# A change to a kernel

A Trainium2 kernel in raw Bass. Each change is traced through the code before it is run; then its result is given, and at the end why.

## The inputs

The reference program's inputs, by name, type and shape:

~~~text
L0_attn_hidden_states: float32 [2, 512, 512]
L0_attn_Wq: float32 [512, 4096]
L0_attn_bq: float32 [4096]
L0_attn_Wk: float32 [512, 4096]
L0_attn_bk: float32 [4096]
L0_attn_Wv: float32 [512, 4096]
L0_attn_bv: float32 [4096]
L0_attn_Wo: float32 [4096, 512]
L0_attn_bo: float32 [512]
L0_attn_gq: float32 [4096]
L0_attn_gk: float32 [4096]
L0_ffn_W_base: float32 [512, 512]
L0_ffn_b_base: float32 [512]
L0_ffn_W_gate: float32 [8, 512]
L0_ffn_W_thr: float32 [1, 512]
L0_ffn_b_thr: float32 [1]
L0_ffn_A: float32 [8, 16, 512]
L0_ffn_B: float32 [8, 512, 16]
~~~

## The kernel

This version passes the check below. Parts that the changes do not touch are left out, as marked.

~~~python
from contextlib import ExitStack
import concourse.bass as bass
from concourse import mybir
F32 = mybir.dt.float32
F32R = mybir.dt.float32r
F16 = mybir.dt.float16
ALU = mybir.AluOpType
ACT = mybir.ActivationFunctionType
AX = mybir.AxisListType
P = 128
def build(nc, x, w_qk, w_vo, tables, bo, w_base, w_in, b_t, b_base, b_thr, out):
    NT = x.shape[0]
    D = x.shape[2]
    C = D // P
    HEADS = w_qk.shape[0]
    INNER = HEADS * P
    PAIRS = HEADS // 2
    TB = NT // 2
    S = TB * P
# ... lines 20 to 27 left out
    BY_BATCH = [(par, g) for b in range(2) for par in range(2) for g in (2 * b, 2 * b + 1)]
    vo_top_scratch = nc.dram_tensor("vo_top_scratch", [2, P], F32, kind="Internal").ap()
    qk_top_scratch = nc.dram_tensor("qk_top_scratch", [HEADS, P, 2], F32, kind="Internal").ap()
    q_k_scratch = nc.dram_tensor("q_k_scratch", [HEADS, 2, P, 2, S], F32, kind="Internal").ap()
    with ExitStack() as ctx:
        def sb(name, shape, dt=F32, stack=ctx):
            return stack.enter_context(nc.sbuf_tensor(name, shape, dt))
        def sem(name):
            return ctx.enter_context(nc.semaphore(name))
        ps = ctx.enter_context(nc.psum_tensor("ps", [P, 8, 512], F32))
        SCORE, YB, VB, OB = 0, 4, 6, 7
        X_UP, W_UP, QK_UP, P_UP = 2.0 ** 10, 2.0 ** 14, 2.0 ** 9, 2.0 ** 14
        V_DOWN = 2.0 ** 15 / (D * W_UP * X_UP)
        Q_DOWN = 2.0 ** 14 / (D * W_UP * X_UP)
        O_DOWN = 0.5 / P_UP
        B_UP = W_UP * X_UP * V_DOWN * 0.5 / W_UP
        LEAST = 1e-20
        X = (0, 1, 2, 3, 2, 3, 6, 7)
        Z = ((4, 5, 6, 7), (7, 2, 3, 6))
        HIDDEN = (2, 0)
        BASE = ((0, 1, 4, 5), (4, 5, 6, 7))
        HW = (6, 2)
# ... lines 50 to 77 left out
        least_q = sb("least_q", [P, HEADS])
        b_abs = sb("b_abs", [P, 2])
        gain_top = sb("gain_top", [P, 2])
        gain_diag = sb("gain_diag", [P, 2, HEADS])
        gain_down = sb("gain_down", [P, HEADS])
# ... lines 83 to 94 stand in the diff
        tops_v = sb("tops_v", [P, P])
        tops_o = sb("tops_o", [P, P])
# ... lines 97 to 101 left out
        o_down = sb("o_down", [P, 1])
        y_down = sb("y_down", [P, 1])
# ... lines 104 to 111 stand in the diff
            q_s = sb("q_s", [P, 2, TOK], F32, a_only)
            u_stage = sb("u_stage", [P, 2, 2 * D], F32, a_only)
        with ExitStack() as b_only:
            vh = sb("vh", [P, NT, 2 * P], F16, b_only)
# ... lines 116 to 121 left out
        otl = sb("otl", [P, 2, TOK], F16)
        o_t = sb("o_t", [P, 2, S])
        z = sb("z", [P, TB, S])
        hw_hi = sb("hw_hi", [P, 2, S], F32R)
# ... lines 126 to 139 stand in the diff
            return ap.bitcast(F16).rearrange("p (w n) -> p w n", w=2)
        wb_stage = rms_row[:, :, :].rearrange("p w n -> p (w n)").rearrange("p (c n) -> p c n", c=C)
        in_stage = wo_stage[:, :, :].rearrange("p h n -> p (h n)")[:, 0:w_in.shape[1]]
# ... lines 143 to 157 left out
        var_ready = sem("var_ready")
        rstd_ready = sem("rstd_ready")
        x_normed = [sem("x_normed0"), sem("x_normed1")]
        x_turned = sem("x_turned")
        xh_ready = sem("xh_ready")
        xl_ready = sem("xl_ready")
        wa_loaded = [sem(f"wa_loaded{slot}") for slot in range(4)]
        wa_hi_ready = sem("wa_hi_ready")
        wa_lo_ready = sem("wa_lo_ready")
        qk_product = sem("qk_product")
# ... lines 168 to 174 stand in the diff
        rms_row_ready = sem("rms_row_ready")
        y_set = sem("y_set")
# ... lines 177 to 196 left out
        v_top_ready = sem("v_top_ready")
        v_top_stored = sem("v_top_stored")
        v_tops_loaded = sem("v_tops_loaded")
# ... lines 200 to 210 left out
        u_loaded = [sem("u_loaded0"), sem("u_loaded1")]
        u_top_ready = sem("u_top_ready")
        u_begun = sem("u_begun")
        q_s_ready = sem("q_s_ready")
        q_hi_ready = sem("q_hi_ready")
        q_lo_ready = sem("q_lo_ready")
        k_out_ready = sem("k_out_ready")
# ... lines 218 to 226 left out
        q_b_ready = sem("q_b_ready")
# ... lines 228 to 233 stand in the diff
        gain_step = sem("gain_step")
# ... lines 235 to 241 left out
        vl_ready = sem("vl_ready")
# ... lines 243 to 274 left out
        def _(sp):
            def load_wa(h, slot):
                return sp.dma_start(wa_stage[:, slot], w_qk[bass.ds(h, 1)].rearrange(
                    "a p w c n -> p (a w) c n")).then_inc(wa_loaded[slot], 16)
# ... lines 279 to 282 left out
            load_wa(1, 1)
            for t in range(TB, NT):
                sp.dma_start(y[:, t, :], x[t]).then_inc(x_loaded[t], 16)
            load_wa(2, 2)
# ... lines 287 to 293 stand in the diff
                             qk_top[:, par, :]).then_inc(qk_top_stored, 16)
            def load_tops(h, par):
                sp.wait_ge(qk_top_stored, 16 * (h - 1))
                sp.sem_inc(u_begun, 1)
                sp.wait_ge(qk_most_ready, h - 1)
                sp.dma_start(qk_tops[:, par], qk_top_scratch[bass.ds(h, 1)].broadcast_to(
                    [P, P, 2])).then_inc(qk_tops_loaded, 16)
            def load_unit(u, slot, read):
# ... lines 302 to 350 stand in the diff
            sp.wait_ge(o_top_ready, 1)
# ... lines 352 to 359 stand in the diff
            sp.dma_start(tops_o[:, :], vo_top_scratch[1:2].broadcast_to([P, P])).then_inc(o_tops_loaded, 16)
            for s in range(2, 4):
# ... lines 362 to 370 stand in the diff
                    if s == 1:
                        sp.wait_ge(wo_lo_ready, 2 * p + 2)
                        sp.dma_start(wo_stage[:, :, :], w_vo[bass.ds(p + PAIRS + 1, 1)].rearrange(
                            "a p (h n) -> p (a h) n", h=2)).then_inc(wo_loaded, 16)
                    if s == 3 and weights:
                        sp.wait_ge(wv_lo_ready, 2 * p + 4)
                        sp.dma_start(wv_stage[:, :, :], w_vo[bass.ds(p + 2, 1)].rearrange(
                            "a p (c n) -> p (a c) n", c=C)).then_inc(wv_loaded, 16)
                sp.wait_ge(high_ready, 4 * n + 4)
                sp.sem_inc(turn_begun, 1)
                if not (first and s < 2):
                    sp.wait_ge(o_product, n - 1)
                    sp.sem_inc(turn_begun, 1)
# ... lines 384 to 386 left out
                sp.sem_inc(turn_begun, 1)
                sp.dma_start_transpose(pair_k[:, s % 2, 1].rearrange("p i k q -> p (i k) q"),
# ... lines 389 to 398 stand in the diff
            for s in range(4):
                step(PAIRS - 2, s, weights=False)
# ... lines 401 to 405 left out
            sp.dma_start(in_stage, w_in).then_inc(ffn_loaded, 16)
# ... lines 407 to 420 left out
        def _(pool):
# ... lines 422 to 435 left out
            for w in range(2):
                pool.memset(acc[:, w, :], 0.0).then_inc(acc_ready, 2)
            for t in range(0, NT, 2):
                ln_roots(0, t, 2)
            def low_q(par, b, count):
                pool.wait_ge(q_hi_ready, count)
                pool.tensor_tensor(pair(qk_out[:, par, b, 1, :])[:, 1, :], q_s[:, par, b * S:(b + 1) * S],
                                   pair(qk_out[:, par, b, 1, :])[:, 0, :], ALU.subtract).then_inc(q_lo_ready, 1)
            def phase_a(i, first=False):
# ... lines 445 to 451 stand in the diff
                        low_q(par, 1, 2 * h + 2)
                    pool.wait_ge(acc_ready, 2 * h + 4)
                    for w in range(2):
                        pool.wait_ge(sq_ready, 5 + 2 * par + w if first else 4 * h + 3 + w)
                        pool.tensor_tensor(acc[:, w, :], acc[:, w, :], squares[:, par, w, :],
                                           ALU.add).then_inc(acc_ready, 1)
            def split_weights(hi_ready, lo_ready, count, lo, stage, hi, up, done):
                pool.wait_ge(hi_ready, count)
# ... lines 460 to 580 left out
                    add_ffn(TB)
# ... lines 582 to 592 stand in the diff
                    act.activation(y[:, t, :], y[:, t, :], ACT.Identity, bias=nmr[:, 0, t:t + 1],
                                   scale=rstd[:, 0, t:t + 1]).then_inc(x_normed[0], 1)
            def high_x(b):
                for t in range(TB * b, TB * b + TB):
                    act.wait_ge(x_turned, t + 1)
                    act.activation(xh[:, :, t * P:(t + 1) * P],
                                   ps[:, X[t], :].rearrange("p (c n) -> p c n", c=C), ACT.Copy,
                                   scale=X_UP).then_inc(xh_ready, 1)
# ... lines 601 to 653 stand in the diff
            def split_wo(pair, slot, h):
                act.activation(wo_hi[:, slot, h, :], wo_stage[:, h, :], ACT.Copy,
                               scale=o_up[:, :]).then_inc(wo_hi_ready, 1)
            with act.Fori(1, PAIRS // 2 - 1) as i:
                for o in range(-2, 2):
                    phase_a(i, o)
            for o in range(-2, 2):
                phase_a(PAIRS // 2 - 1, o)
# ... lines 662 to 681 stand in the diff
                               ACT.Copy, scale=V_DOWN).then_inc(vh_ready, 1)
            def high_k(s, m):
                act.wait_ge(qk_scaled, m + 1)
                act.activation(k_hi[:, s % 2, :], qk_in[:, s, 0, :], ACT.Copy).then_inc(qk_hi_ready, 1)
            def spread(b, bank):
# ... lines 687 to 694 stand in the diff
            act.wait_ge(o_up_ready, 1)
            split_wo(0, 0, 0)
            split_wo(0, 0, 1)
            def evacuate_o(h, s, n):
                act.wait_ge(o_product, n + 1)
                act.sem_inc(o_begun, 1)
                act.activation(o_t[:, s % 2, :], ps[:, OB, :], ACT.Identity, bias=tab[:, 4, bass.ds(h, 1)],
                               scale=O_DOWN).then_inc(o_t_ready, 1)
            def last_output(s, n, bank):
                sl, b = s % 2, s // 2
                act.wait_ge(o_product, n + 1)
                act.activation(ps[:, bank, :], ps[:, bank, :], ACT.Identity,
                               bias=tab[:, 4, HEADS - 2 + sl:HEADS - 1 + sl], scale=O_DOWN).then_inc(o_t_ready, 1)
# ... lines 708 to 735 left out
            def first_steps():
# ... lines 737 to 751 left out
                output(0, 2)
# ... lines 753 to 759 stand in the diff
                def one():
                    act.wait_ge(wo_loaded, 16 * pair + 16)
                    if used is not None:
                        act.sem_inc(o_begun, 1)
# ... lines 764 to 845 left out
        def _(pe):
            def three(outp, lhs, rhs, first, last):
                pe.matmul(outp, lhs[0], rhs[0], start=first, stop=False)
                pe.matmul(outp, lhs[0], rhs[1], start=False, stop=False)
                return pe.matmul(outp, lhs[1], rhs[0], start=False, stop=last)
# ... lines 851 to 864 left out
            def turn_x(b):
                for t in range(TB * b, TB * b + TB):
                    pe.wait_ge(x_normed[t % 2], t // 2 + 1)
# ... lines 868 to 878 stand in the diff
            largest_sums(0)
            pe.wait_ge(xl_ready, TB)
            for pos, (par, g) in enumerate(BY_BATCH):
                if pos < 4:
                    pe.wait_ge(wa_lo_ready, pos + 1)
                if pos == 3:
                    pe.wait_ge(exp_scale_ready, 3)
# ... lines 886 to 904 stand in the diff
                    for c in range(C):
                        ins = three(ps[:, bank, 2 * P * k:2 * P * (k + 1)], (xh[:, c, cols], xl[:, c, cols]),
                                    (wv_hi[:, slot, c], wv_lo[:, slot, c]), c == 0, c == C - 1)
                ins.then_inc(v_product, 1)
            def column_sums(b, bank):
                for w in range(2):
                    for t in range(TB):
                        col = NT * b + TB * w + t
                        tok = slice((TB * b + t) * P, (TB * b + t + 1) * P)
                        ins = pe.matmul(ps[:, bank, col:col + 1], acc[:, w, tok], ones[:, 0:1],
                                        start=True, stop=True)
                ins.then_inc(col_sums, 1)
            def spread(b, bank):
                pe.wait_ge(rms_ready, b + 1)
                for k in range(TB):
                    col = NT * b + TB + k
                    ins = pe.matmul(ps[:, bank, k * P:(k + 1) * P], rms[:, col:col + 1].broadcast_to([P, P]),
                                    ident[:, :], start=True, stop=True)
                ins.then_inc(rms_spread, 1)
# ... lines 924 to 930 stand in the diff
                if pos == 6:
                    spread(0, 4)
# ... lines 933 to 941 stand in the diff
                for h in range(2):
                    ins = three(ps[:, bank, :], (oth[:, h, cols], otl[:, h, cols]),
                                (wo_hi[:, slot, h, :], wo_lo[:, slot, h, :]), h == 0, h == 1)
                ins.then_inc(y_product, 1)
            def scores(n, s, first=False):
                sl = s % 2
                queries = pair(qk_in[:, s, 1, :])
                for i in range(TB):
                    if not first:
                        pe.wait_ge(low_ready, 4 * n - 3 + i)
                    rows = slice(i * P, (i + 1) * P)
# ... lines 953 to 962 left out
            def rows(p, s, par, n, wait=True):
                pair, slot = (p, par) if s == 3 else (p - 1, 1 - par)
# ... lines 965 to 970 left out
            def values(p, s, par, n):
                pair, slot = (p + 1, 1 - par) if s == 3 else (p, par)
                pe.wait_ge(wv_lo_ready, 2 * pair + 2)
                pe.wait_ge(vl_ready, n + 1)
                v_item(slot, 2 * ((s + 1) % 4), VB)
            def step(p, s, par):
                n = 4 * p + s
                pe.wait_ge(qk_lo_ready, n + 1)
                scores(n, s)
                values(p, s, par, n)
                rows(p, s, par, n)
# ... lines 982 to 1002 stand in the diff
                step(1, s, 1)
            with pe.Fori(1, PAIRS // 2 - 1) as i:
# ... lines 1005 to 1093 left out
        def _(dve):
# ... lines 1095 to 1127 left out
            def largest_qk(h, par, slot, count, first=False):
                dve.wait_ge(wa_loaded[slot], count)
                dve.tensor_reduce(qk_top[:, par, :], wa_stage[:, slot].rearrange("p w c n -> p w (c n)"), AX.X,
                                  ALU.max, apply_absolute_value=True).then_inc(qk_top_raw if first else qk_top_ready, 1)
# ... lines 1132 to 1140 left out
            def inverses_up(h, par):
                dve.wait_ge(qk_down_ready, 2 * h + 2)
                dve.reciprocal(qk_up[:, par, :], qk_down[:, par, :]).then_inc(qk_up_ready, 1)
            def query_bias(h, par):
                dve.wait_ge(qk_up_ready, h + 1)
                dve.sem_inc(col_begun, 1)
                dve.tensor_scalar(q_b[:, par:par + 1], tab[:, 0, bass.ds(h, 1)], qk_up[:, par, 0:1], X_UP * Q_DOWN,
                                  ALU.mult, ALU.mult).then_inc(q_b_ready, 1)
            def key_columns(h, par):
                dve.tensor_scalar(k_b[:, par:par + 1], tab[:, 1, bass.ds(h, 1)], qk_up[:, par, 1:2], X_UP,
                                  ALU.mult, ALU.mult).then_inc(k_cols_ready, 1)
                dve.tensor_scalar(k_g[:, par:par + 1], tab[:, 3, bass.ds(h, 1)], qk_down[:, par, 1:2], None,
                                  ALU.mult).then_inc(k_cols_ready, 1)
                dve.tensor_scalar(exp_scale[:, bass.ds(h, 1)], exp_scale[:, bass.ds(h, 1)], qk_down[:, par, 0:1],
                                  None, ALU.mult).then_inc(k_cols_ready, 1)
            def first_factors(h):
                dve.wait_ge(qk_top_summed, h + 1)
                for w in range(2):
                    dve.tensor_scalar(qk_down[:, h, w:w + 1], ps[:, 5, 2 * h + w:2 * h + w + 1], LEAST, 1.0 / W_UP,
# ... lines 1160 to 1183 stand in the diff
                dve.tensor_tensor(tab[:, 3, :], tab[:, 2, :], tab[:, 3, :], ALU.mult).then_inc(gain_step, 1)
            def gain_tops():
                dve.wait_ge(gain_turned, 1)
                dve.tensor_reduce(gain_top[0:HEADS, :], ps[0:HEADS, 6, 0:2 * P].rearrange("p (w n) -> p w n", w=2),
                                  AX.X, ALU.max, apply_absolute_value=True).then_inc(gain_step, 1)
# ... lines 1189 to 1221 left out
            def low_x(tiles):
                for t in tiles:
                    dve.wait_ge(xh_ready, t + 1)
                    cols = slice(t * P, (t + 1) * P)
                    dve.scalar_tensor_tensor(out=xl[:, :, cols],
                                             in0=ps[:, X[t], :].rearrange("p (c n) -> p c n", c=C),
                                             scalar=X_UP, in1=xh[:, :, cols], op0=ALU.mult,
                                             op1=ALU.subtract).then_inc(xl_ready, 1)
# ... lines 1230 to 1239 left out
            largest_of_first(0)
            offsets(0, 2, 2)
# ... lines 1242 to 1251 stand in the diff
            with_bias(1)
# ... lines 1253 to 1259 stand in the diff
            offsets(0, 4, 2)
# ... lines 1261 to 1263 left out
            largest_qk(2, 0, 2, 16)
            low_x(range(TB, NT))
# ... lines 1266 to 1290 stand in the diff
            def value_factors():
                dve.wait_ge(v_tops_loaded, 16)
                dve.tensor_reduce(most_v[:, :], tops_v[:, :], AX.X, ALU.max).then_inc(v_most_ready, 1)
# ... lines 1294 to 1299 left out
            def value_biases():
                dve.tensor_scalar(tab[:, 4, :], tab[:, 4, :], v_up[:, :], B_UP,
                                  ALU.mult, ALU.mult).then_inc(v_bias_ready, 1)
# ... lines 1303 to 1306 left out
            def out_factors():
                dve.wait_ge(o_tops_loaded, 16)
                dve.tensor_reduce(most_o[:, :], tops_o[:, :], AX.X, ALU.max).then_inc(o_most_ready, 1)
                dve.wait_ge(o_most_ready, 1)
                dve.tensor_scalar(o_down[:, :], most_o[:, :], LEAST, 1.0 / W_UP,
                                  ALU.max, ALU.mult).then_inc(o_down_ready, 1)
                dve.wait_ge(o_down_ready, 1)
# ... lines 1314 to 1346 stand in the diff
                dve.tensor_scalar(sq_eps[:, cols], ps[:, bank, cols], 1.0 / (INNER * X_UP * X_UP), RMS_EPS,
                                  ALU.mult, ALU.add).then_inc(var_ready, 1)
# ... lines 1349 to 1356 left out
            def low_wo(h):
                dve.wait_ge(wo_hi_ready, h + 1)
# ... lines 1359 to 1389 stand in the diff
            def add_y(count, tile, bank):
                dve.wait_ge(y_product, count)
                return dve.scalar_tensor_tensor(out=y[:, tile, :], in0=ps[:, bank, :], scalar=y_down[:, :],
# ... lines 1393 to 1419 left out
                                         op1=ALU.subtract).then_inc(low_ready, 1)
# ... lines 1421 to 1443 stand in the diff
                step(1, s, 1)
            with dve.Fori(1, PAIRS // 2 - 1) as i:
# ... lines 1446 to 1586 left out
def kernel(L0_attn_hidden_states, L0_attn_Wq, L0_attn_bq, L0_attn_Wk, L0_attn_bk, L0_attn_Wv, L0_attn_bv,
# ... lines 1588 to 1593 left out
    D, C = x.shape[-1], x.shape[-1] // P
# ... lines 1595 to 1630 left out
~~~

## The check

Each version is built for the chip and then run in the instruction-level simulator with its race detector on. The run must end, and the outputs must be finite and agree with the reference within bounds. A version can fail by a data race, a semaphore race, a deadlock, NaN or inf, wrong values, a read of memory that it has not written, or a refusal by the build. The simulator fills memory that was never written with NaN and refuses most reads of bytes that still belong to an earlier tile.

## Change 1, to the kernel above

~~~diff
--- before.py
+++ after.py
@@ -83,12 +83,12 @@
         gain_up = sb("gain_up", [P, HEADS])
         qk_top = sb("qk_top", [P, 2, 2])
         qk_tops = sb("qk_tops", [P, 2, P, 2])
-        qk_most = sb("qk_most", [P, 2, 2])
-        qk_up = sb("qk_up", [P, 2, 2])
-        qk_down = sb("qk_down", [P, 2, 2])
-        q_b = sb("q_b", [P, 2])
-        k_b = sb("k_b", [P, 2])
-        k_g = sb("k_g", [P, 2])
+        qk_most = sb("qk_most", [P, 4, 2])
+        qk_up = sb("qk_up", [P, 4, 2])
+        qk_down = sb("qk_down", [P, 4, 2])
+        q_b = sb("q_b", [P, 4])
+        k_b = sb("k_b", [P, 4])
+        k_g = sb("k_g", [P, 4])
         vo_top = sb("vo_top", [P, 1 + 2 * PAIRS])
         top_v = sb("top_v", [P, 1])
         top_o = sb("top_o", [P, 1])
@@ -104,8 +104,8 @@
         sb("step_to_128", [P, 32])
         with ExitStack() as a_only:
             wa_stage = sb("wa_stage", [P, 4, 2, C, P], F32, a_only)
-            wa_hi = sb("wa_hi", [P, 2, 2, C, P], F16, a_only)
-            wa_lo = sb("wa_lo", [P, 2, 2, C, P], F16, a_only)
+            wa_hi = sb("wa_hi", [P, 4, 2, C, P], F16, a_only)
+            wa_lo = sb("wa_lo", [P, 4, 2, C, P], F16, a_only)
             squares = sb("squares", [P, 2, 2, TOK], F32, a_only)
             acc = sb("acc", [P, 2, TOK], F32, a_only)
             qk_out = sb("qk_out", [P, 2, 2, 2, S], F32, a_only)
@@ -126,14 +126,15 @@
         hw_lo = sb("hw_lo", [P, 2, S], F32R)
         wb_hi = sb("wb_hi", [P, C, D], F32R)[:, :, :]
         wb_lo = sb("wb_lo", [P, C, D], F32R)[:, :, :]
+        in_hi = sb("in_hi", [P, w_in.shape[1]], F32R)[:, :]
+        in_lo = sb("in_lo", [P, w_in.shape[1]], F32R)[:, :]
+        sb("step_to_128_again", [P, 10])
         wo_hi = sb("wo_hi", [P, 2, 2, D], F16)
         wo_lo = sb("wo_lo", [P, 2, 2, D], F16)
         qk_in = sb("qk_in", [P, 4, 2, S])
         k_hi = sb("k_hi", [P, 2, S], F16)
         k_lo = sb("k_lo", [P, 2, S], F16)
         rms_row = sb("rms_row", [P, 2, TOK])
-        in_hi = sb("in_hi", [P, w_in.shape[1]], F32R)[:, :]
-        in_lo = sb("in_lo", [P, w_in.shape[1]], F32R)[:, :]
         def factors(b):
             return rms_row[:, 0, b * S:(b + 1) * S]
         def pair(ap):
@@ -168,7 +169,7 @@
         bias_ready = sem("bias_ready")
         sq_ready = sem("sq_ready")
         acc_ready = sem("acc_ready")
-        stored = [sem("stored0"), sem("stored1")]
+        stored = [[sem(f"stored{par}_{b}") for b in range(2)] for par in range(2)]
         col_sums = sem("col_sums")
         rms_ready = sem("rms_ready")
         rms_spread = sem("rms_spread")
@@ -228,6 +229,7 @@
         k_cols_ready = sem("k_cols_ready")
         col_begun = sem("col_begun")
         b_abs_ready = sem("b_abs_ready")
+        pe_begun = sem("pe_begun")
         exp_begun = sem("exp_begun")
         qk_top_raw = sem("qk_top_raw")
         gain_turned = sem("gain_turned")
@@ -287,7 +289,8 @@
             load_wa(3, 3)
             sp.dma_start(wv_stage[:, :, :].rearrange("p c n -> p (c n)"), w_vo[0]).then_inc(wv_loaded, 16)
             sp.dma_start(wo_stage[:, :, :].rearrange("p h n -> p (h n)"), w_vo[PAIRS]).then_inc(wo_loaded, 16)
-            sp.dma_start(u_stage[:, 0, :], w_vo[0]).then_inc(u_loaded[0], 16)
+            for u in range(2):
+                sp.dma_start(u_stage[:, u, :], w_vo[u]).then_inc(u_loaded[u], 16)
             def store_tops(h, par):
                 sp.wait_ge(qk_top_ready, h + 1)
                 sp.dma_start(qk_top_scratch[bass.ds(h, 1)].rearrange("a p w -> p (a w)"),
@@ -302,49 +305,59 @@
                 sp.wait_ge(u_top_ready, read)
                 sp.dma_start(u_stage[:, slot, :], w_vo[bass.ds(u, 1)].rearrange(
                     "a p n -> p (a n)")).then_inc(u_loaded[slot], 16)
-            def store_qk(h, par, count):
+            def store_qk(h, par, b, count):
                 sp.wait_ge(k_out_ready, count)
                 sp.sem_inc(u_begun, 1)
                 sp.wait_ge(q_lo_ready, count)
-                sp.dma_start(q_k_scratch[bass.ds(h, 1)].rearrange("a b p w n -> p (a b) (w n)"),
-                             qk_out[:, par].rearrange("p b w n -> p b (w n)")).then_inc(stored[par], 16)
-            def phase_a(i, o, last=False):
+                sp.dma_start(q_k_scratch[bass.ds(h, 1), b].rearrange("a p w n -> p (a w) n"),
+                             qk_out[:, par, b]).then_inc(stored[par][b], 16)
+            def phase_a(i, o, weights=True, tops=True, top=True, unit=True):
                 h, par = 4 * i + o, o % 2
-                if not last or o < 0:
-                    sp.wait_ge(wa_lo_ready, 2 * h + 2)
-                    load_wa(h + 4, o % 4)
-                if last:
-                    load_unit(29 + 2 * o, 1, 29 + 2 * o)
-                else:
-                    load_unit(h - 1, 1 - par, h - 1)
-                load_tops(h + 2, par)
-                if not last or o < 1:
-                    store_tops(h + 3, 1 - par)
-                if last and o < 1:
-                    load_unit(30 + 2 * o, 0, 30 + 2 * o)
-                store_qk(h, par, 2 * h + 2)
+                if weights:
+                    sp.wait_ge(wa_lo_ready, 2 * h + 4)
+                    load_wa(h + 5, (o + 1) % 4)
+                if unit:
+                    load_unit(h + 3, 1 - par, h + 3)
+                if tops:
+                    load_tops(h + 3, 1 - par)
+                if top:
+                    store_tops(h + 4, par)
+                store_qk(h, par, 0, 2 * h + 1)
+                store_qk(h, par, 1, 2 * h + 2)
+            sp.wait_ge(wa_lo_ready, 2)
+            load_wa(4, 0)
+            sp.wait_ge(wa_lo_ready, 4)
+            load_wa(5, 1)
             store_tops(2, 0)
             load_tops(2, 0)
-            sp.wait_ge(wa_lo_ready, 2)
-            load_wa(4, 0)
             store_tops(3, 1)
+            load_unit(2, 0, 2)
+            load_unit(3, 1, 3)
             load_tops(3, 1)
-            sp.wait_ge(wa_lo_ready, 4)
-            load_wa(5, 1)
-            store_qk(0, 0, 3)
+            sp.wait_ge(x_turned, NT)
+            for t in range(NT):
+                sp.dma_start(y[:, t, :], bo).then_inc(y_set, 16)
+            store_qk(0, 0, 0, 1)
+            store_qk(1, 1, 0, 2)
+            sp.wait_ge(wa_lo_ready, 6)
+            load_wa(6, 2)
             store_tops(4, 0)
-            store_qk(1, 1, 4)
+            load_tops(4, 0)
+            store_qk(0, 0, 1, 3)
+            store_tops(5, 1)
+            load_unit(4, 0, 4)
+            store_qk(1, 1, 1, 4)
             with sp.Fori(1, PAIRS // 2 - 1) as i:
                 for o in range(-2, 2):
                     phase_a(i, o)
-            for o in range(-2, 2):
-                phase_a(PAIRS // 2 - 1, o, last=True)
-                if o == -2:
-                    sp.wait_ge(v_top_ready, 1)
-                    sp.dma_start(vo_top_scratch[0], top_v[:, :]).then_inc(v_top_stored, 16)
-                if o == -1:
-                    sp.wait_ge(v_top_stored, 16)
-                    sp.dma_start(tops_v[:, :], vo_top_scratch[0:1].broadcast_to([P, P])).then_inc(v_tops_loaded, 16)
+            phase_a(PAIRS // 2 - 1, -2)
+            phase_a(PAIRS // 2 - 1, -1, weights=False)
+            sp.wait_ge(v_top_ready, 1)
+            sp.dma_start(vo_top_scratch[0], top_v[:, :]).then_inc(v_top_stored, 16)
+            phase_a(PAIRS // 2 - 1, 0, weights=False, top=False)
+            sp.wait_ge(v_top_stored, 16)
+            sp.dma_start(tops_v[:, :], vo_top_scratch[0:1].broadcast_to([P, P])).then_inc(v_tops_loaded, 16)
+            phase_a(PAIRS // 2 - 1, 1, weights=False, top=False, tops=False, unit=False)
             def load_qk(pair, s):
                 src = q_k_scratch[bass.ds(2 * pair + s % 2, 1), s // 2:s // 2 + 1]
                 sp.dma_start(qk_in[:, s], src.rearrange("a b p w n -> p (a b w) n")).then_inc(qk_loaded[s], 16)
@@ -352,8 +365,9 @@
             sp.dma_start(vo_top_scratch[1], top_o[:, :]).then_inc(o_top_stored, 16)
             sp.wait_ge(wv_lo_ready, 2)
             sp.dma_start(wv_stage[:, :, :].rearrange("p c n -> p (c n)"), w_vo[1]).then_inc(wv_loaded, 16)
-            sp.wait_ge(stored[0], 16)
-            sp.wait_ge(stored[1], 16)
+            for par in range(2):
+                for b in range(2):
+                    sp.wait_ge(stored[par][b], 16)
             for s in range(2):
                 load_qk(0, s)
             sp.wait_ge(o_top_stored, 16)
@@ -362,9 +376,6 @@
                 load_qk(0, s)
             def step(p, s, first=False, weights=True, more=True):
                 n = 4 * p + s
-                if first:
-                    for t in range(2 * s, 2 * s + 2):
-                        sp.dma_start(y[:, t, :], bo).then_inc(y_set, 16)
                 if more:
                     sp.wait_ge(scores_ready, 4 * n + 4)
                     load_qk(p + 1, s)
@@ -389,10 +400,10 @@
                                        pair_q[:, 1].rearrange("p i k -> p (i k)")).then_inc(low_turned, 16)
             for s in range(4):
                 step(0, s, first=True)
-                if s < 2:
-                    store_qk(HEADS - 2 + s, s, 2 * HEADS - 1 + s)
-            sp.wait_ge(stored[0], 16 * PAIRS)
-            sp.wait_ge(stored[1], 16 * PAIRS)
+                store_qk(HEADS - 2 + s % 2, s % 2, s // 2, 2 * HEADS - 3 + s)
+            for par in range(2):
+                for b in range(2):
+                    sp.wait_ge(stored[par][b], 16 * PAIRS)
             with sp.Fori(1, PAIRS - 2) as p:
                 for s in range(4):
                     step(p, s)
@@ -445,7 +456,9 @@
                 for par in range(2):
                     h = 2 * i + par
                     if first:
-                        low_q(par, 0, par + 1)
+                        if par == 0:
+                            low_q(0, 0, 1)
+                            low_q(1, 0, 2)
                         low_q(par, 1, par + 3)
                     else:
                         low_q(par, 0, 2 * h + 1)
@@ -582,11 +595,11 @@
             add_ffn(TB + 2)
         @block.scalar
         def _(act):
-            def high_wa(h, par, slot):
+            def high_wa(h, slot):
                 act.wait_ge(qk_up_ready, h + 1)
                 for w in range(2):
-                    act.activation(wa_hi[:, par, w], wa_stage[:, slot, w], ACT.Copy,
-                                   scale=qk_up[:, par, w:w + 1]).then_inc(wa_hi_ready, 1)
+                    act.activation(wa_hi[:, slot, w], wa_stage[:, slot, w], ACT.Copy,
+                                   scale=qk_up[:, slot, w:w + 1]).then_inc(wa_hi_ready, 1)
             def norm_x(*tiles):
                 for t in tiles:
                     act.wait_ge(nmr_ready, t // 2 + 1)
@@ -601,53 +614,56 @@
             norm_x(0)
             norm_x(2)
             high_x(0)
-            high_wa(0, 0, 0)
-            high_wa(1, 1, 1)
-            norm_x(4, 6)
+            high_wa(0, 0)
+            high_wa(1, 1)
+            norm_x(4)
+            norm_x(6)
+            high_x(1)
             act.wait_ge(tab_loaded, 16)
             def bias_columns(h, par):
                 act.activation(q_k_bias[:, par, :], tab[:, 0:2, bass.ds(h, 1)].rearrange(
                     "p w a -> p (w a)"), ACT.Copy, scale=X_UP).then_inc(bias_ready, 1)
-            def square(par, g, count):
+            def square(par, g, slot, count):
                 w, b = g % 2, g // 2
                 act.wait_ge(qk_product, count)
                 act.activation(squares[:, par, w, b * S:(b + 1) * S], ps[:, 4 * par + g, :],
                                ACT.Square, bias=q_k_bias[:, par, w:w + 1],
-                               scale=qk_down[:, par, w:w + 1]).then_inc(sq_ready, 1)
-            def query(par, g):
+                               scale=qk_down[:, slot, w:w + 1]).then_inc(sq_ready, 1)
+            def query(par, g, slot):
                 b = g // 2
                 act.activation(q_s[:, par, b * S:(b + 1) * S], ps[:, 4 * par + g, :], ACT.Identity,
-                               bias=q_b[:, par:par + 1], scale=Q_DOWN).then_inc(q_s_ready, 1)
+                               bias=q_b[:, slot:slot + 1], scale=Q_DOWN).then_inc(q_s_ready, 1)
                 act.activation(pair(qk_out[:, par, b, 1, :])[:, 0, :], ps[:, 4 * par + g, :], ACT.Identity,
-                               bias=q_b[:, par:par + 1], scale=Q_DOWN).then_inc(q_hi_ready, 1)
-            def item(par, g, count):
-                square(par, g, count)
+                               bias=q_b[:, slot:slot + 1], scale=Q_DOWN).then_inc(q_hi_ready, 1)
+            def item(par, g, slot, count):
+                square(par, g, slot, count)
                 if g % 2 == 0:
-                    query(par, g)
+                    query(par, g, slot)
             bias_columns(0, 0)
             bias_columns(1, 1)
             act.wait_ge(bias_ready, 2)
             for pos, (par, g) in enumerate(BY_BATCH):
                 if pos == 0 or pos == 2:
                     act.wait_ge(q_b_ready, par + 1)
-                item(par, g, pos + 1)
-                if pos == 2:
-                    high_x(1)
+                item(par, g, par, pos + 1)
+                if pos == 3:
+                    high_wa(2, 2)
                 if pos == 5:
-                    high_wa(2, 0, 2)
+                    high_wa(3, 3)
             def phase_a(i, o):
                 h, par = 4 * i + o, o % 2
-                high_wa(h + 1, 1 - par, (o + 1) % 4)
+                high_wa(h + 2, (o + 2) % 4)
                 bias_columns(h, par)
                 act.wait_ge(bias_ready, h + 1)
                 act.wait_ge(acc_ready, 2 * h + 2)
                 act.sem_inc(exp_begun, 1)
                 act.wait_ge(q_b_ready, h + 1)
-                act.sem_inc(exp_begun, 1)
-                act.wait_ge(stored[par], 16 * (2 * i + o // 2))
-                act.sem_inc(exp_begun, 1)
                 for g in range(4):
-                    item(par, g, 4 * h + g + 1)
+                    if g % 2 == 0:
+                        act.sem_inc(exp_begun, 1)
+                        act.wait_ge(stored[par][g // 2], 16 * (2 * i + o // 2))
+                        act.sem_inc(exp_begun, 1)
+                    item(par, g, o % 4, 4 * h + g + 1)
             def split_wv(pair, slot, c):
                 act.activation(wv_hi[:, slot, c:c + 2, :], wv_stage[:, c:c + 2, :],
                                ACT.Copy, scale=v_up[:, :]).then_inc(wv_hi_ready, 1)
@@ -662,20 +678,21 @@
             act.wait_ge(v_up_ready, 1)
             split_wv(0, 0, 0)
             split_wv(0, 0, 2)
-            high_wa(HEADS - 1, 1, 3)
             for pos, (par, g) in enumerate(BY_BATCH[0:6]):
                 if pos == 0 or pos == 2:
                     act.wait_ge(acc_ready, 2 * HEADS - 2 + pos)
                     act.wait_ge(q_b_ready, HEADS - 1 + par)
-                    act.wait_ge(stored[par], 16 * (PAIRS - 1))
                     bias_columns(HEADS - 2 + par, par)
                     act.wait_ge(bias_ready, HEADS - 1 + par)
-                item(par, g, 8 * (PAIRS - 1) + pos + 1)
+                if pos % 2 == 0:
+                    act.wait_ge(stored[par][g // 2], 16 * (PAIRS - 1))
+                item(par, g, 2 + par, 8 * (PAIRS - 1) + pos + 1)
                 if pos == 3:
                     act.wait_ge(wv_loaded, 32)
                     split_wv(1, 1, 0)
                     split_wv(1, 1, 2)
-            square(*BY_BATCH[6], 8 * PAIRS - 1)
+            act.wait_ge(stored[1][1], 16 * (PAIRS - 1))
+            square(*BY_BATCH[6], 3, 8 * PAIRS - 1)
             def evacuate_v(item, tile, bank):
                 act.wait_ge(v_product, item)
                 act.activation(vh[:, tile:tile + 2, :], ps[:, bank, :].rearrange("p (t n) -> p t n", t=2),
@@ -687,8 +704,8 @@
                 act.wait_ge(rms_spread, b + 1)
                 act.activation(factors(b), ps[:, bank, :], ACT.Copy, scale=QK_UP).then_inc(rms_row_ready, 1)
             spread(0, 4)
-            query(*BY_BATCH[6])
-            square(*BY_BATCH[7], 8 * PAIRS)
+            query(*BY_BATCH[6], 3)
+            square(*BY_BATCH[7], 3, 8 * PAIRS)
             high_k(0, 0)
             evacuate_v(1, 0, VB)
             high_k(1, 1)
@@ -753,7 +770,7 @@
                 high_k(0, 4)
                 for i in range(TB):
                     high_halves(2, 0, i)
-                evacuate_v(4, 6, VB)
+                evacuate_v(4, 6, YB + 1)
                 wo_part(1, 1, 0, None)()
                 step(0, 3, 0, wo_part(1, 1, 1, None))
             def wo_part(pair, slot, h, used):
@@ -868,11 +885,11 @@
                     for c in range(C):
                         ins = pe.transpose(ps[:, X[t], c * P:(c + 1) * P], y[:, t, c * P:(c + 1) * P], ident[:, :])
                     ins.then_inc(x_turned, 1)
-            def q_or_k(par, g):
+            def q_or_k(par, g, slot):
                 w, b = g % 2, g // 2
                 cols = slice(b * S, (b + 1) * S)
                 for c in range(C):
-                    ins = three(ps[:, 4 * par + g, :], (wa_hi[:, par, w, c], wa_lo[:, par, w, c]),
+                    ins = three(ps[:, 4 * par + g, :], (wa_hi[:, slot, w, c], wa_lo[:, slot, w, c]),
                                 (xh[:, c, cols], xl[:, c, cols]), c == 0, c == C - 1)
                 ins.then_inc(qk_product, 1)
             turn_x(0)
@@ -886,19 +903,22 @@
                     turn_x(1)
                 if pos == 4:
                     pe.wait_ge(xl_ready, NT)
-                q_or_k(par, g)
+                q_or_k(par, g, par)
                 if pos == 0:
                     largest_sums(1)
                     turn_tables()
                 if pos == 1:
                     spread_tops()
-            def phase_a(i):
-                for par in range(2):
-                    pe.wait_ge(wa_lo_ready, 4 * i + 2 * par + 2)
-                    for g in range(4):
-                        q_or_k(par, g)
-            with pe.Fori(1, PAIRS - 1) as i:
-                phase_a(i)
+            def phase_a(i, o):
+                h, par = 4 * i + o, o % 2
+                pe.wait_ge(wa_lo_ready, 2 * h + 2)
+                pe.sem_inc(pe_begun, 1)
+                pe.wait_ge(k_out_ready, 2 * h - 2)
+                for g in range(4):
+                    q_or_k(par, g, o % 4)
+            with pe.Fori(1, PAIRS // 2) as i:
+                for o in range(-2, 2):
+                    phase_a(i, o)
             def v_item(slot, tile, bank):
                 for k in range(2):
                     cols = slice((tile + k) * P, (tile + k + 1) * P)
@@ -924,7 +944,8 @@
             for pos, (par, g) in enumerate(BY_BATCH):
                 if pos == 0 or pos == 2:
                     pe.wait_ge(wa_lo_ready, 2 * (HEADS - 1 + par))
-                q_or_k(par, g)
+                    pe.wait_ge(k_out_ready, 2 * (HEADS - 3 + par))
+                q_or_k(par, g, 2 + par)
                 if pos == 4:
                     pe.wait_ge(acc_ready, 2 * HEADS + 4)
                     column_sums(0, 0)
@@ -933,9 +954,7 @@
             pe.wait_ge(q_hi_ready, 2 * HEADS)
             pe.wait_ge(wv_lo_ready, 2)
             v_item(0, 0, VB)
-            pe.wait_ge(acc_ready, 2 * HEADS + 8)
-            pe.wait_ge(k_out_ready, 2 * HEADS)
-            column_sums(1, YB + 1)
+            pe.wait_ge(k_out_ready, 2 * HEADS - 1)
             pe.wait_ge(var_ready, 5)
             def y_item(slot, tile, bank):
                 cols = slice(tile * P, (tile + 1) * P)
@@ -982,21 +1001,26 @@
                 attend(n - 1, (s - 1) % 2, (s - 1) % 4 // 2)
             pe.wait_ge(qk_lo_ready, 1)
             scores(0, 0, first=True)
+            pe.wait_ge(acc_ready, 2 * HEADS + 8)
+            pe.wait_ge(k_out_ready, 2 * HEADS)
+            column_sums(1, YB + 1)
             v_item(0, 2, OB)
             spread(1, YB)
             pe.wait_ge(qk_lo_ready, 2)
             scores(1, 1)
             values(0, 1, 0, 1)
+            pe.wait_ge(var_ready, 6)
+            v_item(0, 6, YB + 1)
             pe.wait_ge(qk_lo_ready, 3)
             scores(2, 2)
             attend(0, 0, 0)
-            values(0, 2, 0, 2)
             pe.wait_ge(otl_ready, 1)
             attend(1, 1, 0)
             pe.wait_ge(qk_lo_ready, 4)
             scores(3, 3)
             values(0, 3, 0, 3)
             pe.wait_ge(rms_row_ready, 2)
+            pe.wait_ge(vl_ready, 4)
             rows(0, 3, 0, 3, wait=False)
             attend(2, 0, 1)
             for s in range(4):
@@ -1160,24 +1184,24 @@
                                       ALU.max, ALU.mult).then_inc(qk_down_ready, 1)
                 dve.sem_inc(qk_most_ready, 1)
                 inverses_up(h, h)
-            def next_factors(h, par):
+            def next_factors(h, par, slot):
                 dve.wait_ge(qk_tops_loaded, 16 * (h - 1))
-                dve.tensor_reduce(qk_most[:, par, :], qk_tops[:, par].rearrange("p q w -> p w q"), AX.X,
+                dve.tensor_reduce(qk_most[:, slot, :], qk_tops[:, par].rearrange("p q w -> p w q"), AX.X,
                                   ALU.max).then_inc(qk_most_ready, 1)
                 dve.wait_ge(qk_most_ready, h + 1)
                 dve.sem_inc(col_begun, 1)
-                dve.tensor_scalar(qk_down[:, par, 0:1], qk_most[:, par, 0:1], least_q[:, bass.ds(h, 1)], 1.0 / W_UP,
+                dve.tensor_scalar(qk_down[:, slot, 0:1], qk_most[:, slot, 0:1], least_q[:, bass.ds(h, 1)], 1.0 / W_UP,
                                   ALU.max, ALU.mult).then_inc(qk_down_ready, 1)
-                dve.tensor_scalar(qk_down[:, par, 1:2], qk_most[:, par, 1:2], LEAST, 1.0 / W_UP,
+                dve.tensor_scalar(qk_down[:, slot, 1:2], qk_most[:, slot, 1:2], LEAST, 1.0 / W_UP,
                                   ALU.max, ALU.mult).then_inc(qk_down_ready, 1)
-                inverses_up(h, par)
-                query_bias(h, par)
-                key_columns(h, par)
-            def low_wa(h, par, slot):
+                inverses_up(h, slot)
+                query_bias(h, slot)
+                key_columns(h, slot)
+            def low_wa(h, slot):
                 for w in range(2):
                     dve.wait_ge(wa_hi_ready, 2 * h + w + 1)
-                    dve.scalar_tensor_tensor(out=wa_lo[:, par, w], in0=wa_stage[:, slot, w], scalar=qk_up[:, par, w:w + 1],
-                                             in1=wa_hi[:, par, w], op0=ALU.mult,
+                    dve.scalar_tensor_tensor(out=wa_lo[:, slot, w], in0=wa_stage[:, slot, w],
+                                             scalar=qk_up[:, slot, w:w + 1], in1=wa_hi[:, slot, w], op0=ALU.mult,
                                              op1=ALU.subtract).then_inc(wa_lo_ready, 1)
             def gain_products():
                 dve.wait_ge(tab_loaded, 16)
@@ -1242,10 +1266,10 @@
             normed(3)
             largest_of_first(1)
             with_bias(0)
-            low_x((0,))
+            low_x((0, 1, 2))
             first_factors(0)
-            low_x((1, 2, 3))
-            low_wa(0, 0, 0)
+            low_x((3,))
+            low_wa(0, 0)
             query_bias(0, 0)
             gain_products()
             largest_qk(1, 1, 1, 16, first=True)
@@ -1253,7 +1277,7 @@
             x_moments(4)
             first_factors(1)
             gain_tops()
-            low_wa(1, 1, 1)
+            low_wa(1, 1)
             query_bias(1, 1)
             read_tops()
             x_moments(6)
@@ -1266,25 +1290,32 @@
             scale_tables()
             key_columns(0, 0)
             key_columns(1, 1)
-            def store_k(par, b, h, count):
+            def store_k(par, b, slot, count):
                 dve.wait_ge(sq_ready, count)
                 dve.tensor_scalar(qk_out[:, par, b, 0, :], ps[:, 4 * par + 2 * b + 1, :],
-                                  k_b[:, par:par + 1], k_g[:, par:par + 1],
+                                  k_b[:, slot:slot + 1], k_g[:, slot:slot + 1],
                                   ALU.add, ALU.mult).then_inc(k_out_ready, 1)
-            dve.wait_ge(k_cols_ready, 6)
-            store_k(0, 0, 0, 2)
-            largest_qk(3, 1, 3, 16)
-            store_k(1, 0, 1, 4)
-            store_k(0, 1, 0, 6)
-            next_factors(2, 0)
-            store_k(1, 1, 1, 8)
-            low_wa(2, 0, 2)
-            largest_qk(4, 0, 0, 32)
             def largest_of_unit(u, slot, count):
                 dve.wait_ge(u_loaded[slot], count)
                 dve.sem_inc(col_begun, 1)
                 dve.tensor_reduce(vo_top[:, bass.ds(u + 1, 1)], u_stage[:, slot, :], AX.X, ALU.max,
                                   apply_absolute_value=True).then_inc(u_top_ready, 1)
+            dve.wait_ge(k_cols_ready, 6)
+            store_k(0, 0, 0, 2)
+            largest_of_unit(0, 0, 16)
+            largest_qk(3, 1, 3, 16)
+            largest_of_unit(1, 1, 16)
+            store_k(1, 0, 1, 4)
+            next_factors(2, 0, 2)
+            largest_qk(4, 0, 0, 32)
+            low_wa(2, 2)
+            largest_of_unit(2, 0, 32)
+            store_k(0, 1, 0, 6)
+            next_factors(3, 1, 3)
+            largest_qk(5, 1, 1, 32)
+            low_wa(3, 3)
+            largest_of_unit(3, 1, 32)
+            store_k(1, 1, 1, 8)
             def largest_value():
                 dve.wait_ge(u_top_ready, 1 + PAIRS)
                 dve.tensor_reduce(top_v[:, :], vo_top[:, 0:1 + PAIRS], AX.X, ALU.max).then_inc(v_top_ready, 1)
@@ -1314,33 +1345,30 @@
                 dve.reciprocal(o_up[:, :], o_down[:, :]).then_inc(o_up_ready, 1)
                 dve.tensor_scalar(y_down[:, :], o_down[:, :], v_down[:, :], 1.0 / B_UP,
                                   ALU.mult, ALU.mult).then_inc(y_down_ready, 1)
-            def phase_a(i, o, last=False):
+            def phase_a(i, o, top=True):
                 h, par = 4 * i + o, o % 2
-                if last and o == -2:
-                    largest_value()
-                next_factors(h + 1, 1 - par)
-                if last and o == 0:
-                    value_factors()
-                    value_biases()
-                if not last or o < 1:
-                    largest_qk(h + 3, 1 - par, (o + 3) % 4, 16 * (i + (o + 3) // 4 + 1))
-                low_wa(h + 1, 1 - par, (o + 1) % 4)
-                dve.wait_ge(stored[par], 16 * (2 * i + o // 2))
-                dve.sem_inc(col_begun, 1)
+                next_factors(h + 2, par, (o + 2) % 4)
+                if top:
+                    largest_qk(h + 4, par, o % 4, 16 * (i + (o + 4) // 4 + 1))
+                low_wa(h + 2, (o + 2) % 4)
                 dve.wait_ge(k_cols_ready, 3 * h + 3)
-                if last:
-                    largest_of_unit(28 + 2 * o, 0, 16 * (15 + o))
-                store_k(par, 0, h, 4 * h + 2)
-                if last:
-                    largest_of_unit(29 + 2 * o, 1, 16 * (15 + o))
-                else:
-                    largest_of_unit(h - 2, par, 16 * (2 * i + o // 2))
-                store_k(par, 1, h, 4 * h + 4)
+                for b in range(2):
+                    dve.sem_inc(col_begun, 1)
+                    dve.wait_ge(stored[par][b], 16 * (2 * i + o // 2))
+                    dve.sem_inc(col_begun, 1)
+                    store_k(par, b, o % 4, 4 * h + 2 * b + 2)
+                    if b == 0:
+                        largest_of_unit(h + 2, par, 16 * (2 * i + o // 2 + 2))
             with dve.Fori(1, PAIRS // 2 - 1) as i:
                 for o in range(-2, 2):
                     phase_a(i, o)
-            for o in range(-2, 2):
-                phase_a(PAIRS // 2 - 1, o, last=True)
+            largest_value()
+            phase_a(PAIRS // 2 - 1, -2)
+            phase_a(PAIRS // 2 - 1, -1)
+            phase_a(PAIRS // 2 - 1, 0, top=False)
+            value_factors()
+            value_biases()
+            phase_a(PAIRS // 2 - 1, 1, top=False)
             def mean_squares(b, bank):
                 cols = slice(NT * b, NT * b + NT)
                 dve.wait_ge(col_sums, b + 1)
@@ -1359,31 +1387,30 @@
                 dve.scalar_tensor_tensor(out=wo_lo[:, 0, h, :], in0=wo_stage[:, h, :], scalar=o_up[:, :],
                                          in1=wo_hi[:, 0, h, :], op0=ALU.mult,
                                          op1=ALU.subtract).then_inc(wo_lo_ready, 1)
-            next_factors(HEADS - 1, 1)
             largest_out()
-            low_wa(HEADS - 1, 1, 3)
             low_wv(0, 0)
             low_wv(0, 2)
-            dve.wait_ge(stored[0], 16 * (PAIRS - 1))
+            dve.wait_ge(stored[0][0], 16 * (PAIRS - 1))
             dve.wait_ge(k_cols_ready, 3 * HEADS)
-            store_k(0, 0, HEADS - 2, 8 * PAIRS - 6)
-            dve.wait_ge(stored[1], 16 * (PAIRS - 1))
-            store_k(1, 0, HEADS - 1, 8 * PAIRS - 4)
+            store_k(0, 0, 2, 8 * PAIRS - 6)
+            dve.wait_ge(stored[1][0], 16 * (PAIRS - 1))
+            store_k(1, 0, 3, 8 * PAIRS - 4)
             mean_squares(0, 0)
             low_wv(1, 0)
             low_wv(1, 2)
-            store_k(0, 1, HEADS - 2, 8 * PAIRS - 2)
+            dve.wait_ge(stored[0][1], 16 * (PAIRS - 1))
+            store_k(0, 1, 2, 8 * PAIRS - 2)
             out_factors()
             dve.wait_ge(rms_ready, 1)
             scores_down(0, 0, 0, 0)
-            store_k(1, 1, HEADS - 1, 8 * PAIRS)
+            dve.wait_ge(stored[1][1], 16 * (PAIRS - 1))
+            store_k(1, 1, 3, 8 * PAIRS)
             def split_v(item, tile, bank):
                 dve.wait_ge(vh_ready, item)
                 dve.scalar_tensor_tensor(out=vl[:, tile:tile + 2, :],
                                          in0=ps[:, bank, :].rearrange("p (t n) -> p t n", t=2),
                                          scalar=V_DOWN, in1=vh[:, tile:tile + 2, :], op0=ALU.mult,
                                          op1=ALU.subtract).then_inc(vl_ready, 1)
-            mean_squares(1, YB + 1)
             split_v(1, 0, VB)
             low_wo(0)
             low_wo(1)
@@ -1421,23 +1448,25 @@
             def add_rows(s, n):
                 for k in range(2):
                     add_y(2 * n - 5 + k, 2 * ((s + 1) % 4) + k, YB + k).then_inc(y_added, 1)
-            def step(p, s, par, first=False, value=True, rows=True, down=True):
+            def step(p, s, par, first=False, value=True, rows=True, down=True, bank=VB):
                 n = 4 * p + s
                 sl = s % 2
                 maxima(n, sl)
+                if first:
+                    mean_squares(1, YB + 1)
                 if rows:
                     add_rows((s - 1) % 4, n - 1)
                 inverses(n, sl)
                 for i in range(TB):
                     low_halves(n, sl, i, first)
                 if value:
-                    split_v(n + 2, 2 * ((s + 1) % 4), OB if first else VB)
+                    split_v(n + 2, 2 * ((s + 1) % 4), bank)
                 if down:
                     if first:
                         dve.wait_ge(rms_ready, 2)
                     scores_down(n + 1, 2 * p + (s + 1) % 2 + (2 if s == 3 else 0), 1 - sl, (s + 1) % 4 // 2)
             for s in range(4):
-                step(0, s, 0, first=s == 0, rows=False)
+                step(0, s, 0, first=s == 0, rows=False, bank=(OB, VB, YB + 1, VB)[s])
             dve.wait_ge(y_down_ready, 1)
             dve.wait_ge(y_set, 16 * NT)
             for s in range(4):
~~~

### Trace

1. Hunks in order.
 - `qk_most`, `qk_up`, `qk_down`, `q_b`, `k_b`, `k_g`, `wa_hi` and `wa_lo` grow from 2 to 4 slots.
 - `in_hi`/`in_lo` move ahead of `wo_hi`, with a 40-byte pad after them.
 - `stored` becomes four semaphores by parity and batch. `pe_begun` is new.
 - SP: two early unit loads, `store_qk` per batch, tops and units loaded further ahead, `y_set` DMAs moved up behind `x_turned`.
 - Pool: `low_q(1, 0, 2)` moves ahead of the par 0 additions.
 - ACT: slots by head mod 4, `high_x(1)` ahead of the items, `high_wa(2, 2)` after pos 3, `high_wa(3, 3)` after pos 5, per-batch `stored` waits, `evacuate_v(4, 6, YB + 1)`.
 - PE: slotted `q_or_k`, a loop over `PAIRS // 2` with a `k_out_ready` wait, `column_sums(1, ...)` moved, tile 6 into bank `YB + 1`.
 - DVE: factors two heads ahead, `store_k` interleaved with them, units throughout phase A, `mean_squares(1, ...)` inside the first step.

2. Loop sizes. The old final units (`29 + 2 * o` at o = 1 is 31) and the old loop's last unit (23) fit PAIRS = 16, HEADS = 32. The new PE loop has i = 1..7, so h = 2..29, with heads 30 and 31 after it. SP's `load_unit(h + 3, ...)` covers units 5..31 for h = 2..28, and DVE's `largest_of_unit(h + 2, ...)` covers 4..31. Units 0..4 are in the prologue. The counts agree: unit 4 (i=1, o=-2) waits for 16*(2-1+2) = 48 in slot 0, after loads 0, 2 and 4.

3. Does the SP prologue deadlock against DVE? SP waits for `wa_lo_ready` 4, stores tops 2, loads them, stores tops 3 after `largest_qk(3, ...)`, and loads units 2 and 3 after unit reductions 0 and 1, which precede `store_k(1, 0, ...)`. DVE's `next_factors(2, 0, 2)` needs the first tops load, already issued. `largest_qk(4, 0, 0, 32)` needs `load_wa(4, 0)`, also issued. The `wa_lo_ready` 6 wait is met by `low_wa(2, 2)`, which needs ACT only up to pos 3. No cycle appears.

4. Steady trip h = 6 (i=2, o=-2). `largest_qk(10, 0, 2, 16*(2+0+1))` needs 48 on slot 2, that is heads 2, 6 and 10, and head 10 was issued in SP's phase 5. `load_tops(9, 1)` needs `qk_most_ready` 8, from `next_factors(7)` in DVE phase 5. `store_tops(10, 0)` needs `qk_top_ready` 11, from DVE phase 6, whose tops 8 were loaded in SP phase 5. Progress is assured.

5. Slot reuse at h = 6: ACT writes `wa_hi` slot 0 for head 8 after its square of head 5 waited for `qk_product` 24, so PE has finished head 4. DVE rewrites `q_b` slot 0 after `store_k` of head 5, whose `sq_ready` wait places ACT beyond head 4's queries. These accesses are ordered.

6. `qk_out` reuse: ACT and DVE each wait on `stored[par][b]` before rewriting that batch. At i=1, o=-2 the count is 16*(2-1) = 16, the first store. Pool writes follow `q_hi_ready` from ACT. Batches are covered separately.

7. Prologue counts: `store_k` runs (0,0), (1,0), (0,1), (1,1), making `k_out_ready` 1, 2, 3, 4 in that order. Pool's order is (0,0), (1,0), (0,1), (1,1) as well. SP's four calls use 1, 2, 3, 4 to match. Thus in the first two heads the counter is by batch, while from head 2 on it is two per head in sequence.

8. PE now relies on that counter for PSUM reuse: `pe.wait_ge(k_out_ready, 2 * h - 2)`. For h = 3 it waits for 4, and heads 0 and 1 are both complete. For h = 6 it waits for 10, so heads 0..4 are complete. What does h = 2 get?

9. At i = 1, o = -2: h = 2, par = 0. PE waits for `wa_lo_ready` 6 and `k_out_ready` 2, then writes banks 0, 1, 2, 3. Count 2 is reached by `store_k(0, 0, 0, 2)` and `store_k(1, 0, 1, 4)`. Head 0's second batch, `store_k(0, 1, 0, 6)`, reads bank 4*0+2*1+1 = 3 and makes the count 3.

10. Could `wa_lo_ready` 6 supply the order? DVE's printed order is `low_wa(2, 2)`, `largest_of_unit(2, 0, 32)`, `store_k(0, 1, 0, 6)`. Value 6 comes before that read. ACT's `high_wa(2, 2)` sits after pos 3, so the value implies only items 0..3. Items 4 and 5, which read banks 2 and 3, follow. Previously `low_wa(2, 0, 2)` followed all four `store_k` calls, so that wait did cover them.

11. The other PE waits on the way, among them `wa_lo_ready` 1..4, `exp_scale_ready` 3 and `xl_ready` NT at pos 4, are all before the pos 4 and pos 5 products whose readers are at issue. The hunk shows `def phase_a` directly after `spread_tops()`. No wait lies between pos 7 and the loop. Hence head 2's g = 2 write to bank 2 is unordered with ACT's square and two queries at pos 4, and its g = 3 write to bank 3 with ACT's square at pos 5 and `store_k(0, 1, ...)`.

12. PE does four product groups (pos 6, 7, then g 0, 1) between bank 2's old and new contents, so simulated times may not overlap, but time is not an order. The Trainium skill's PSUM page warns that TensorE writing against a reader in one bank and quadrant is not arbitrated, and asks for a semaphore guard by bank.

13. Remaining places. `high_x(1)` earlier on ACT: it needs `turn_x(1)` at PE pos 3, and PE pos 0..2 need no ACT item; the producer of `exp_scale_ready` is left out. `y` refill waits for `x_turned` NT, after the last transposes. Heads 30 and 31 wait for 58 and 60, correct in the sequential regime. `v_item(0, 6, YB + 1)` waits for `var_ready` 6, after `mean_squares(1, ...)` has read that bank. `in_hi` moving up offsets part of the growth of 8 KiB (for C = 4) in `a_only`; the full layout is left out, so no total is formed.

14. Forecast: the first fault is the missing order at h = 2, where `2 * h - 2` assumes per-head counting but the prologue counts by batch. A detector that goes by semaphores should report a race on PSUM bank 2 or 3 between PE and ACT or DVE. The remaining chance of a pass is that the detector goes by actual overlap.

Verdict before the run: it fails with a data race (chance of passing: 13 in 100).

### Result

The version failed with a data race.

~~~text
PsumBankConflict: PSUM bank conflict (core 0): PE WRITE(ps) and the earlier Activation READ(ps) both use PSUM bank 2, partitions 0-31, and nothing orders them: the earlier instruction is Activation instruction #31 and engine PE is only synchronized with Activation instructions through #28.
Prior Instruction I-1299 : ACT Activation out=[dt.float16@qk_out_set+3072:[[8192, 128], [1, 512]]] in=[dt.float32@ps_set+1024:[[4096, 128], [1, 512]], dt.float32@q_b_set:[[4, 128], [1, 1]], 0.0000019073486328125, 0] func=ActivationFunctionType.Identity  update:S[q_hi_ready]++1
Current Instruction I-2683 :  PE Matmult out=[dt.float32@ps_set+1024:[[4096, 128], [1, 512]]] in=[dt.float16@xh_set+512:[[4096, 128], [1, 512]], dt.float16@wa_hi_set+2048:[[4096, 128], [1, 128]]] start_tensor_calc=True stop_tensor_calc=False tile_size=(128, 128) tile_position=(0, 0) 
~~~

## Trying a fix

Steps 9 to 11 found this: I-2683 writes bank 2 as head 2's g = 2, and Activation #31, I-1299, is the pos 4 query. PE needs `k_out_ready` 3 once before its loop; raising the loop's count would also hold back every later head.

~~~diff
--- before.py
+++ after.py
@@ -917,4 +917,5 @@
                 for g in range(4):
                     q_or_k(par, g, o % 4)
+            pe.wait_ge(k_out_ready, 3)
             with pe.Fori(1, PAIRS // 2) as i:
                 for o in range(-2, 2):
~~~

Count 3 comes from `store_k(0, 1, 0, 6)`, which itself waits for ACT's pos 5 square, so both batches of head 0 have left banks 2 and 3. That `store_k` needs only items PE issued earlier, so no cycle arises. Heads 3 to 31 already have sufficient counts. The remaining risk is a second fault in the moved tiles or in the left-out Pool and ACT lines that the first one hid. Chance of passing: 80 in 100.

The patched version passed the check.

The pass confirms that PE lacked an order behind `store_k(0, 1, 0, 6)`; the patched version was not run on a chip. The patch cures the fault and keeps every hunk. It also holds head 2's g = 0 and g = 1 products for count 3, which their banks 0 and 1 do not need. "every later head" should be heads 3 to 29. "needs only items PE issued earlier" omits DVE's preceding `largest_of_unit(2, 0, 32)`, fed by SP. Banks 2 and 3 held only batch 1.

## Why change 1 failed

The rule comes from the message: two engines in one PSUM bank and 32-partition quadrant, with no order between them. Before the change, `low_wa(2, 0, 2)` stood behind all four `store_k` calls, so PE's `wa_lo_ready` wait carried that order. The Trainium skill's PSUM page says hardware neither arbitrates nor stalls such accesses, so a chip could raise a collision error and return wrong data if they overlapped in time; if PE's write came first, the readers would get head 2's products (not run).

The trace in hindsight. The forecast was right. Steps 8 to 11 decided it: per-head counting against a per-batch prologue, then `wa_lo_ready` 6 tested as a substitute and rejected. The message names bank 2 with PE against ACT, as step 11 did; its bank 3 pair lies later and was not reached, and the patched version's wait for 3 covers it.

Step 12 is false: "four product groups (pos 6, 7, then g 0, 1)". Bank 2's old contents come from pos 4, so pos 5, 6, 7, g 0 and g 1 intervene: five. Step 7's "from head 2 on it is two per head in sequence" goes too far: heads 30 and 31 are stored by batch again, `store_k(0, 0, 2, 8 * PAIRS - 6)` then `store_k(1, 0, 3, 8 * PAIRS - 4)`; the verdict does not rest on it.

The doubt in step 14 is settled: the checker reports missing synchronisation, not actual overlap. Step 13 left the layout total and the producer of `exp_scale_ready` to left-out lines; the patched version's pass covers them in the simulator.

To carry over. When a counting semaphore guards buffer reuse across a prologue and a loop, list its increments in issue order and check the loop's first trip separately, especially where the prologue counts by batch and the loop by head. When a producer is moved earlier, list the accesses its semaphore used to order.
